# Gated latent cross-attention, then a top-four mixture-of-experts feed-forward layer

A Trainium2 kernel in raw Bass, and a series of changes to it. Each change is traced through the code, then its result is given.

The attention half takes sixteen heads in four groups of four, and each trip of `Fori(0, NQ)` first forms the rotated queries and, from them, `u_hi` and `u_lo`, then walks eight batches. In a batch the tensor engine computes scores into the three `bank_b` banks, the vector engine takes the row maximum, the scalar engine applies the exponential, gpsimd scales `probs` by `rinv`, and the tensor engine turns, attends and projects. Operands are split into high and low `F32R` parts, so that `three_pass` multiplies close to full precision. The second half routes tokens to experts, gathers 512 rows per item, runs the expert layers and adds the gated rows back by scatter. Ordering between engines is explicit: every buffer and PSUM bank is handed over by counting semaphores that run on across loop trips.

## The inputs

The reference program's inputs, by name, type and shape:

~~~text
x: float32 [8, 112, 512]
ctx_512: float32 [8, 375, 128]
g_xattn: float32 [1]
g_ffn: float32 [1]
L0_xattn_Wq: float32 [2048, 512]
L0_xattn_w_kc_q: float32 [16, 128, 384]
L0_xattn_w_kc_kv: float32 [16, 128, 128]
L0_xattn_W_qr: float32 [16, 384, 64]
L0_xattn_W_kr: float32 [16, 128, 64]
L0_xattn_Wo: float32 [512, 2048]
L0_ffn_router_w: float32 [512, 8]
L0_ffn_w1: float32 [8, 512, 1024]
L0_ffn_w2: float32 [8, 1024, 1024]
L0_ffn_w3: float32 [8, 1024, 512]
~~~

## The kernel

This version passes the check below. Parts that the changes do not touch are left out, as marked.

~~~python
from contextlib import ExitStack
import numpy as np
import concourse.bass as bass
from concourse import mybir
ALU = mybir.AluOpType
ACT = mybir.ActivationFunctionType
AX_X = mybir.AxisListType.X
F32 = mybir.dt.float32
F32R = mybir.dt.float32r
U32 = mybir.dt.uint32
P = 128
B, S, D = 8, 112, 512
L, DC = 375, 128
LC, LP = 3, 125
LE = 376
H, KH, DQ, R = 16, 128, 384, 64
HQ = 4
NQ = H // HQ
DK = D // P
QC = DQ // P
NC2 = 2
TC = B * S // NC2
EPS = 1e-5
def three_pass(mm, out, lhs_hi, lhs_lo, rhs_hi, rhs_lo, first, last):
    mm(out, lhs_hi, rhs_hi, start=first, stop=False)
    mm(out, lhs_hi, rhs_lo, start=False, stop=False)
    return mm(out, lhs_lo, rhs_hi, start=False, stop=last)
def build_attention(nc, io, keep):
    acc, ident, ffn_gate = keep["acc"], keep["ident"], keep["ffn_gate"]
    with ExitStack() as ctx:
        def sb(name, shape, dt=F32):
            return ctx.enter_context(nc.sbuf_tensor(name, shape, dt))
        def sem(name):
            return ctx.enter_context(nc.semaphore(name))
        def psum(name, shape):
            return ctx.enter_context(nc.psum_tensor(name, shape, F32))
# ... lines 37 to 65 left out
        xn = setup.enter_context(nc.sbuf_tensor("xn", [S, B, D], F32))
        kvr = setup.enter_context(nc.sbuf_tensor("kvr", [LP, B * LC, DC], F32))
        kv_raw = setup.enter_context(nc.sbuf_tensor("kv_raw", [LP, B * LC, DC], F32))
        kv_rot = setup.enter_context(nc.sbuf_tensor("kv_rot", [LP, B * LC, DC], F32))
        cos_k = setup.enter_context(nc.sbuf_tensor("cos_k", [LP, LC, DC], F32))
        sin_k = setup.enter_context(nc.sbuf_tensor("sin_k", [LP, LC, DC], F32))
# ... lines 72 to 81 left out
        qhk_hi = queries.enter_context(nc.sbuf_tensor("qhk_hi", [P, 2, TC], F32R))
        qhk_lo = queries.enter_context(nc.sbuf_tensor("qhk_lo", [P, 2, TC], F32R))
        roped = queries.enter_context(nc.sbuf_tensor("roped", [P, 2, QC, TC], F32))
        turned = queries.enter_context(nc.sbuf_tensor("turned", [P, 2, QC, TC], F32))
        g_mat = queries.enter_context(nc.sbuf_tensor("g_mat", [P, 2, QC, DC], F32))
# ... lines 87 to 129 left out
        u_hi_ready = sem("u_hi_ready")
        u_ready = sem("u_ready")
        sc_done = sem("sc_done")
        max_ready = sem("max_ready")
        exp_ready = sem("exp_ready")
        inv_ready = sem("inv_ready")
        prob_ready = sem("prob_ready")
        pT_done = sem("pT_done")
        pT_hi_ready = sem("pT_hi_ready")
        pT_ready = sem("pT_ready")
        cx_done = sem("cx_done")
        cx_hi_ready = sem("cx_hi_ready")
        cx_ready = sem("cx_ready")
        o_done = sem("o_done")
        acc_ready = sem("acc_ready")
        def latent_bank(c, i):
            return (bank_b + bank_q + bank_b[0:1])[QC * c + i]
        def score_bank(b, hh):
            return bank_b[(HQ * b + hh + 1) % 3]
        ROPE = [(0, 1, 2), (3, 4, 5, 6, 7)]
        KV_ORDER = (3, 4, 5, 6, 0, 1, 2, 7)
        def rope_context(engine, kind):
            half = DC // 2
            for n, b in enumerate(ROPE[kind]):
                at = slice(LC * b, LC * (b + 1))
                engine.tensor_tensor(kv_rot[:, at, 0:half], kv_raw[:, at, half:DC], sin_k[:, :, 0:half], ALU.mult).then_inc(rope_step[kind], 1)
                engine.tensor_tensor(kv_rot[:, at, half:DC], kv_raw[:, at, 0:half], sin_k[:, :, half:DC], ALU.mult).then_inc(rope_step[kind], 1)
                engine.tensor_tensor(kvr[:, at, :], kv_raw[:, at, :], cos_k[:], ALU.mult).then_inc(rope_step[kind], 1)
                engine.wait_ge(rope_step[kind], 3 * n + 3)
                engine.tensor_tensor(kvr[:, at, :], kvr[:, at, :], kv_rot[:, at, :], ALU.add).then_inc(kvr_ready[kind], 1)
        def wait_roped(engine, b):
            kind = 0 if b in ROPE[0] else 1
            engine.wait_ge(kvr_ready[kind], ROPE[kind].index(b) + 1)
        block = ctx.enter_context(nc.Block())
        HEAD_DMAS = 6 * 16
        @block.sync
        def _(sp):
            def load_head(h, s):
                for dst, name in ((wq_raw, "wq"), (wc_raw, "wc"), (wqr, "wqr"), (wkr, "wkr"), (wkv, "wkv"), (wo, "wo")):
                    sp.dma_start(dst[:, s], io[name][h]).then_inc(head_loaded[s], 16)
            for c in range(4):
                sp.dma_start(acc[:, 2 * c:2 * c + 2, :], io["x"].rearrange("(b s) d -> s b d", s=S)[:, 2 * c:2 * c + 2, :]).then_inc(x_loaded[c], 16)
            sp.dma_start(gate_col[:], io["g_xattn"].partition_broadcast(P)).then_inc(gate_loaded, 16)
            sp.dma_start(ffn_gate[:], io["g_ffn"].partition_broadcast(P)).then_inc(gate_loaded, 16)
            sp.dma_start(cos_k[:], io["cos_k"]).then_inc(kv_loaded, 16)
            sp.dma_start(sin_k[:], io["sin_k"]).then_inc(kv_loaded, 16)
            sp.dma_start(kv_raw[:].rearrange("p (b c) d -> p b c d", c=LC),
                         io["ctx"].rearrange("b (c p) d -> p b c d", p=LP)).then_inc(kv_loaded, 16)
            sp.dma_start(ident[:], io["ident"]).then_inc(ident_loaded, 16)
            load_head(0, 0)
            sp.dma_start(cos_q[:], io["cos_q"]).then_inc(const_loaded, 16)
            sp.dma_start(sin_q[:], io["sin_q"]).then_inc(const_loaded, 16)
            load_head(1, 1)
            with sp.Fori(0, H // 2 - 1) as i:
                for s in range(2):
                    sp.wait_ge(w_ready, 2 * (2 * i + s) + 2)
                    sp.sem_inc(w_slot_free, 1)
                    sp.wait_ge(gm_done, 2 * i + s + 1)
                    load_head(2 * i + s + 2, s)
        @block.gpsimd
        def _(pool):
            pool.memset(kvT_hi[:, :, L:LE].bitcast(F32), 0.0).then_inc(pad_ready, 1)
            pool.memset(kvT_lo[:, :, L:LE].bitcast(F32), 0.0).then_inc(pad_ready, 1)
            def low_part(h, s):
                pool.wait_ge(w_hi_ready, 2 * h + 1)
                pool.tensor_tensor(wq_lo[:, s], wq_raw[:, s], wq_hi[:, s].bitcast(F32), ALU.subtract).then_inc(w_ready, 1)
                pool.wait_ge(w_hi_ready, 2 * h + 2)
                pool.tensor_tensor(wc_lo[:, s], wc_raw[:, s], wc_hi[:, s].bitcast(F32), ALU.subtract).then_inc(w_ready, 1)
            pool.wait_ge(kv_loaded, 48)
            rope_context(nc.gpsimd, 1)
            pool.wait_ge(const_loaded, 32)
            with pool.Fori(0, NQ) as j:
                low_part(HQ * j, 0)
                low_part(HQ * j + 1, 1)
                for k in range(HQ):
                    for c in range(2):
                        for i in range(QC):
                            pool.wait_ge(swap_ready, QC * (2 * (HQ * j + k) + c) + i + 1)
                            v = turned[:, c, i, :].rearrange("p (b s) -> p b s", s=S)
                            pool.tensor_tensor(v, v, sin_q[:, i:i + 1, :].to_broadcast([P, B // 2, S]), ALU.mult).then_inc(sine_ready, 1)
                    if k + 2 < HQ:
                        low_part(HQ * j + k + 2, k % 2)
                for b in range(B):
                    for hh in range(HQ):
                        pool.wait_ge(inv_ready, HQ * (B * j + b) + hh + 1)
                        pool.tensor_tensor(probs[:, hh, :], probs[:, hh, :], rinv[:, hh:hh + 1].to_broadcast([S, L]), ALU.mult).then_inc(prob_ready, 1)
        @block.scalar
        def _(act):
            act.wait_ge(gate_loaded, 32)
# ... lines 219 to 223 left out
            for n in range(B):
                act.wait_ge(setup_T, n + 1)
                nc.scalar.activation(xnT_hi[:, :, n * S:(n + 1) * S], bank_b[n % 3][:, 0:DK * S].rearrange("p (k s) -> p k s", k=DK),
                                     ACT.Copy).then_inc(setup_hi, 1)
            for n, b in enumerate(KV_ORDER, B):
                at = slice(LC * b, LC * (b + 1))
                wait_roped(act, b)
                nc.scalar.activation(kvr_hi[:, at, :], kvr[:, at, :], ACT.Copy).then_inc(kvr_hi_ready, 1)
                act.wait_ge(setup_T, n + 1)
                nc.scalar.activation(kvT_hi[:, b, 0:L], bank_b[n % 3][:, 0:L], ACT.Copy).then_inc(setup_hi, 1)
            with act.Fori(0, NQ) as j:
                def g_and_m(k):
                    h = HQ * j + k
                    act.wait_ge(gm_done, h + 1)
                    if k >= 2:
                        act.wait_ge(u_done, 2 * (h - 2) + 2)
                    nc.scalar.activation(g_mat[:, k % 2, :, :], bank_g[0][:, 0:QC * DC].rearrange("p (c d) -> p c d", c=QC),
                                         ACT.Copy).then_inc(g_ready, 1)
                    nc.scalar.activation(m_hi[:, k, :], bank_m[:, :], ACT.Copy, scale=tanh_gate[:]).then_inc(m_hi_ready, 1)
                def q_high(k):
                    for c in range(2):
                        act.wait_ge(q_done, 2 * (HQ * j + k) + c + 1)
                        nc.scalar.activation(qhk_hi[:, c, :], bank_q[c][:, 0:TC], ACT.Copy).then_inc(q_hi_ready, 1)
                def u_high(k, c):
                    act.wait_ge(u_done, 2 * (HQ * j + k) + c + 1)
                    nc.scalar.activation(u_hi[:, k, c * TC:(c + 1) * TC], bank_g[1 - c][:, 0:TC], ACT.Copy).then_inc(u_hi_ready, 1)
                def exp(b, hh):
                    n = HQ * (B * j + b) + hh
                    act.wait_ge(max_ready, n + 1)
                    if b:
                        act.wait_ge(pT_done, n - HQ + 1)
                    nc.scalar.activation(probs[:, hh, :], score_bank(b, hh)[0:S, 0:L], ACT.Exp, bias=nmax[:, hh:hh + 1],
                                         accum_out=rowsum[:, hh:hh + 1]).then_inc(exp_ready, 1)
                def w_high(k):
                    t = k % 2
                    act.wait_ge(head_loaded[t], HEAD_DMAS * (2 * j + k // 2 + 1))
                    if k >= 2:
                        act.wait_ge(lat_done, 2 * QC * (HQ * j + k - 1))
                    nc.scalar.activation(wq_hi[:, t], wq_raw[:, t], ACT.Copy).then_inc(w_hi_ready, 1)
                    nc.scalar.activation(wc_hi[:, t], wc_raw[:, t], ACT.Copy).then_inc(w_hi_ready, 1)
                w_high(0)
                act.wait_ge(tanh_ready, 1)
                g_and_m(0)
                w_high(1)
                q_high(0)
                for k in range(HQ):
                    h = HQ * j + k
                    half = P // 2
                    for c in range(2):
                        for i in range(QC):
                            n = QC * (2 * h + c) + i
# ... lines 275 to 277 left out
                            lat = latent_bank(c, i)
                            nc.scalar.activation(turned[0:half, c, i, :], lat[half:P, 0:TC], ACT.Copy).then_inc(swap_half, 1)
                            nc.scalar.activation(turned[half:P, c, i, :], lat[0:half, 0:TC], ACT.Copy).then_inc(swap_ready, 1)
                    if k + 1 < HQ:
                        g_and_m(k + 1)
                        q_high(k + 1)
                        if k + 2 < HQ:
                            w_high(k + 2)
                        for c in range(2):
                            u_high(k, c)
                exp(0, 0)
                exp(0, 1)
                u_high(HQ - 1, 0)
                u_high(HQ - 1, 1)
                exp(0, 2)
                exp(0, 3)
                def context_hi(b):
                    g = B * j + b
                    act.wait_ge(cx_done, g + 1)
                    if b >= 2:
                        act.wait_ge(o_done, g - 1)
                    nc.scalar.activation(cx_hi[:, b % 2, :], bank_m[:, 0:HQ * S], ACT.Copy).then_inc(cx_hi_ready, 1)
                for b in range(B):
                    g = B * j + b
                    for hh in range(HQ):
                        n = HQ * g + hh
                        act.wait_ge(pT_done, n + 1)
                        if b >= 2 and hh == 0:
                            act.wait_ge(cx_done, g - 1)
                        nc.scalar.activation(pT_hi[:, b % 2, :, hh * S:(hh + 1) * S],
                                             bank_g[hh % 2][0:LP, 0:LC * S].rearrange("p (c s) -> p c s", c=LC), ACT.Copy).then_inc(pT_hi_ready, 1)
                        if b + 1 < B:
                            exp(b + 1, hh)
                    if b:
                        context_hi(b - 1)
                context_hi(B - 1)
        @block.vector
        def _(dve):
            dve.sem_inc(acc_ready, 1)
            nc.vector.memset(eps_col[:], EPS).then_inc(eps_ready, 1)
            for b in range(B):
                dve.wait_ge(x_loaded[b // 2], 16)
                nc.vector.bn_stats(stats[:, b, :], acc[:, b, :]).then_inc(stats_ready, 1)
            for b in range(B):
                dve.wait_ge(stats_ready, b + 1)
                nc.vector.bn_aggr(mean_var[:, b, :], stats[:, b, :]).then_inc(mv_ready, 1)
            dve.wait_ge(std_ready, 1)
            nc.vector.reciprocal(rstd[:], rstd[:]).then_inc(rstd_ready, 1)
            dve.wait_ge(rstd_ready, 1)
            for b in range(B):
                nc.vector.tensor_scalar(xn[:, b, :], acc[:, b, :], mean_var[:, b, 0:1], rstd[:, b:b + 1],
                                        ALU.subtract, ALU.mult).then_inc(xn_ready, 1)
            for n in range(B):
                dve.wait_ge(setup_hi, n + 1)
                nc.vector.tensor_tensor(xnT_lo[:, :, n * S:(n + 1) * S], bank_b[n % 3][:, 0:DK * S].rearrange("p (k s) -> p k s", k=DK),
                                        xnT_hi[:, :, n * S:(n + 1) * S].bitcast(F32), ALU.subtract).then_inc(setup_lo, 1)
            dve.wait_ge(kv_loaded, 48)
            rope_context(nc.vector, 0)
# ... lines 336 to 345 left out
            with dve.Fori(0, NQ) as j:
                def m_low(k):
                    dve.wait_ge(m_hi_ready, HQ * j + k + 1)
                    nc.vector.scalar_tensor_tensor(out=m_lo[:, k, :], in0=bank_m[:, :], scalar=tanh_gate[:], in1=m_hi[:, k, :].bitcast(F32),
                                                   op0=ALU.mult, op1=ALU.subtract).then_inc(m_ready, 1)
                def q_low(k):
                    for c in range(2):
                        dve.wait_ge(q_hi_ready, 2 * (HQ * j + k) + c + 1)
                        nc.vector.tensor_tensor(qhk_lo[:, c, :], bank_q[c][:, 0:TC], qhk_hi[:, c, :].bitcast(F32), ALU.subtract).then_inc(q_ready, 1)
                def cosine_part(k, c, i):
                    n = QC * (2 * (HQ * j + k) + c) + i
                    dve.wait_ge(swap_ready, n + 1)
                    nc.vector.tensor_tensor(roped[:, c, i, :].rearrange("p (b s) -> p b s", s=S),
                                            latent_bank(c, i)[:, 0:TC].rearrange("p (b s) -> p b s", s=S),
                                            cos_q[:, i:i + 1, :].to_broadcast([P, B // 2, S]), ALU.mult).then_inc(cosine_ready, 1)
                def add_sine(k, c, i):
                    n = QC * (2 * (HQ * j + k) + c) + i
                    dve.wait_ge(cosine_ready, n + 1)
                    dve.wait_ge(sine_ready, n + 1)
                    nc.vector.tensor_tensor(roped[:, c, i, :], roped[:, c, i, :], turned[:, c, i, :], ALU.add).then_inc(rope_ready, 1)
                def u_low(k, c):
                    dve.wait_ge(u_hi_ready, 2 * (HQ * j + k) + c + 1)
                    nc.vector.tensor_tensor(u_lo[:, k, c * TC:(c + 1) * TC], bank_g[1 - c][:, 0:TC], u_hi[:, k, c * TC:(c + 1) * TC].bitcast(F32),
                                            ALU.subtract).then_inc(u_ready, 1)
                def row_max(b, hh):
                    n = HQ * (B * j + b) + hh
                    dve.wait_ge(sc_done, n + 1)
                    nc.vector.tensor_reduce(nmax[:, hh:hh + 1], score_bank(b, hh)[0:S, 0:L], AX_X, ALU.max,
                                            negate=True).then_inc(max_ready, 1)
                def invert_sum(b, hh):
                    n = HQ * (B * j + b) + hh
                    dve.wait_ge(exp_ready, n + 1)
                    nc.vector.reciprocal(rinv[:, hh:hh + 1], rowsum[:, hh:hh + 1]).then_inc(inv_ready, 1)
                def accumulate(b):
                    g = B * j + b
                    dve.wait_ge(o_done, g + 1)
                    nc.vector.tensor_tensor(acc[:, b, :], bank_q[b % 2][0:S, :], acc[:, b, :], ALU.add).then_inc(acc_ready, 1)
                def context_lo(b):
                    dve.wait_ge(cx_hi_ready, B * j + b + 1)
                    nc.vector.tensor_tensor(cx_lo[:, b % 2, :], bank_m[:, 0:HQ * S], cx_hi[:, b % 2, :].bitcast(F32),
                                            ALU.subtract).then_inc(cx_ready, 1)
                m_low(0)
                q_low(0)
# ... lines 389 to 398 left out
                        add_sine(k, 1, i)
                    if k + 1 < HQ:
                        m_low(k + 1)
                        q_low(k + 1)
                        for c in range(2):
                            u_low(k, c)
                invert_sum(0, 0)
                invert_sum(0, 1)
                u_low(HQ - 1, 0)
                u_low(HQ - 1, 1)
                row_max(0, 2)
                row_max(0, 3)
                invert_sum(0, 2)
                invert_sum(0, 3)
                for b in range(B):
                    g = B * j + b
                    for hh in range(HQ):
                        n = HQ * g + hh
                        if b + 1 < B:
                            row_max(b + 1, hh)
                        dve.wait_ge(pT_hi_ready, n + 1)
                        nc.vector.tensor_tensor(pT_lo[:, b % 2, :, hh * S:(hh + 1) * S],
                                                bank_g[hh % 2][0:LP, 0:LC * S].rearrange("p (c s) -> p c s", c=LC),
                                                pT_hi[:, b % 2, :, hh * S:(hh + 1) * S].bitcast(F32), ALU.subtract).then_inc(pT_ready, 1)
                        if b + 1 < B:
                            invert_sum(b + 1, hh)
                        if b >= 3 and hh == 0:
                            accumulate(b - 3)
                    if b:
                        context_lo(b - 1)
                accumulate(B - 3)
                context_lo(B - 1)
                accumulate(B - 2)
                accumulate(B - 1)
        @block.tensor
        def _(pe):
# ... lines 435 to 451 left out
            with pe.Fori(0, NQ) as j:
                def g_and_m(k):
                    h = HQ * j + k
                    s = k % 2
                    pe.wait_ge(head_loaded[s], HEAD_DMAS * (2 * j + k // 2 + 1))
                    if k == 1:
                        pe.wait_ge(g_ready, h)
                    elif k:
                        pe.wait_ge(u_ready, 2 * (h - 1))
                    for c in range(QC):
                        mm(bank_g[0][:, c * DC:(c + 1) * DC], wqr[:, s, c * P:(c + 1) * P], wkr[:, s, :], start=True, stop=True)
                    if k:
                        pe.wait_ge(m_ready, h)
                    mm(bank_m[:, :], wkv[:, s, :], wo[:, s, :], start=True, stop=True).then_inc(gm_done, 1)
# ... lines 466 to 488 left out
                def score_query(k, c):
                    h = HQ * j + k
                    m = 2 * h + c
                    if c == 0:
                        pe.wait_ge(g_ready, h + 1)
                        if k:
                            pe.wait_ge(u_ready, m - 1)
                    elif k + 1 < HQ:
                        pe.wait_ge(g_ready, h + 2)
                    else:
                        pe.wait_ge(u_ready, m - 1)
                    for i in range(QC):
                        pe.wait_ge(rope_ready, QC * m + i + 1)
                        last = mm(bank_g[1 - c][:, 0:TC], g_mat[:, k % 2, i, :], roped[:, c, i, :], start=(i == 0), stop=(i == QC - 1))
                    last.then_inc(u_done, 1)
                def scores(b, hh):
                    n = HQ * (B * j + b) + hh
                    if HQ * b + hh >= 3:
                        pe.wait_ge(exp_ready, n - 2)
                    at = slice(b * S, (b + 1) * S)
                    three_pass(mm, score_bank(b, hh)[0:S, 0:LE], u_hi[:, hh, at], u_lo[:, hh, at], kvT_hi[:, b, :], kvT_lo[:, b, :],
                               True, True).then_inc(sc_done, 1)
# ... lines 511 to 520 left out
                last_h = HQ * j + HQ - 1
                pe.wait_ge(cosine_ready, 2 * QC * last_h + 2)
                scores(0, 0)
                pe.wait_ge(cosine_ready, 2 * QC * last_h + 3)
                scores(0, 1)
                score_query(HQ - 1, 0)
                score_query(HQ - 1, 1)
                scores(0, 2)
                pe.wait_ge(u_ready, 2 * last_h + 1)
                scores(0, 3)
                def turn(b, hh):
                    n = HQ * (B * j + b) + hh
                    pe.wait_ge(prob_ready, n + 1)
                    if HQ * b + hh >= 2:
                        pe.wait_ge(pT_ready, n - 1)
                    for c in range(LC):
                        last = nc.tensor.transpose(bank_g[hh % 2][0:LP, c * S:(c + 1) * S], probs[:, hh, c * LP:(c + 1) * LP], ident[0:S, 0:S])
                    last.then_inc(pT_done, 1)
                def attend(b, c):
                    g = B * j + b
                    if c == 0:
                        pe.wait_ge(pT_ready, HQ * g + HQ)
                        if b:
                            pe.wait_ge(cx_ready, g)
                    last = three_pass(mm, bank_m[:, 0:HQ * S], kvr_hi[:, LC * b + c, :], kvr_lo[:, LC * b + c, :],
                                      pT_hi[:, b % 2, c, :], pT_lo[:, b % 2, c, :], c == 0, c == LC - 1)
                    if c == LC - 1:
                        last.then_inc(cx_done, 1)
                def project(b, hh):
                    g = B * j + b
                    if hh == 0:
                        pe.wait_ge(cx_ready, g + 1)
                        if b >= 2:
                            pe.wait_ge(acc_ready, g)
                    at = slice(hh * S, (hh + 1) * S)
                    last = three_pass(mm, bank_q[b % 2][0:S, :], cx_hi[:, b % 2, at], cx_lo[:, b % 2, at], m_hi[:, hh, :], m_lo[:, hh, :],
                                      hh == 0, hh == HQ - 1)
                    if hh == HQ - 1:
                        last.then_inc(o_done, 1)
                pe.wait_ge(u_ready, 2 * HQ * j + 2 * HQ)
                pe.wait_ge(m_ready, HQ * j + HQ)
                pe.wait_ge(kvr_lo_ready, 1)
                for b in range(B):
                    for hh in range(HQ):
                        turn(b, hh)
                        if b + 1 < B:
                            scores(b + 1, hh)
                        if b and hh:
                            attend(b - 1, hh - 1)
                        if b >= 2 and hh:
                            project(b - 2, hh - 1)
                    if b >= 2:
                        project(b - 2, HQ - 1)
                for hh in range(HQ):
                    project(B - 2, hh)
                    if hh < LC:
                        attend(B - 1, hh)
                for hh in range(HQ):
                    project(B - 1, hh)
E = 8
TOPK = 4
FI = 1024
FK = FI // P
CAP = 512
BLK = CAP // P
MAXOVF = TOPK * B * S // (CAP + 1)
NI = E + MAXOVF
NIT = 16
UNIT = 1024
NU = 16
RAW = 4
HOT = 3
AHEAD = 4
RING = 8
ROWS = B * S + CAP
def build_experts(nc, io, out, keep):
    acc, ident, ffn_gate = keep["acc"], keep["ident"], keep["ffn_gate"]
    assert B * S <= 2 * CAP
    with ExitStack() as ctx:
        def sb(name, shape, dt=F32):
            return ctx.enter_context(nc.sbuf_tensor(name, shape, dt))
        def sem(name):
            return ctx.enter_context(nc.semaphore(name))
        def psum(name, shape):
            return ctx.enter_context(nc.psum_tensor(name, shape, F32))
        xn_rows = nc.dram_tensor("xn_rows", [ROWS, D], F32, kind="Internal").ap()
# ... lines 607 to 612 left out
        w_lo = sb("w_lo", [P, RING, UNIT], F32R)
        iota = sb("iota", [S, CAP])
        pad_row = sb("pad_row", [P, BLK])
        pos_tab = sb("pos_tab", [S, NIT, B])
        row_tab = sb("row_tab", [S, NIT, B, 4], F32R)
        experts = sb("experts", [1, NIT], mybir.dt.int32)
        n_items = sb("n_items", [1, 1], mybir.dt.int32)
        idx_next = sb("idx_next", [P, BLK], U32)
        idx = sb("idx", [P, BLK], U32)
        gate_next = sb("gate_next", [P, BLK])
        gate = sb("gate", [P, BLK])
        lists = sb("lists", [P, BLK, 4])
        row_f = sb("row_f", [P, BLK])
        routing = ExitStack()
        def rb(name, shape, dt=F32):
            return routing.enter_context(nc.sbuf_tensor(name, shape, dt))
# ... lines 629 to 655 left out
        ovf = rb("ovf", [P, E])
        ovf_pair = rb("ovf_pair", [P, E, E])
        ovf_at = rb("ovf_at", [P, E])
        n_ovf = rb("n_ovf", [P, 1])
        sel = rb("sel", [P, E, E])
        items_f = rb("items_f", [P, NIT])
        gate_ovf = rb("gate_ovf", [S, E, B])
        routing.close()
        onehot = sb("onehot", [S, HOT, CAP], F32R)
        xg = sb("xg", [P, BLK, D])
        xT_hi = sb("xT_hi", [P, DK, CAP], F32R)
        xT_lo = sb("xT_lo", [P, DK, CAP], F32R)
        h_full = sb("h_full", [P, 2, CAP])
# ... lines 669 to 710 left out
        def turn_bank(n, i):
            return bank_y[i] if isinstance(n, int) else bank_t
        block = ctx.enter_context(nc.Block())
        TURN_H = (14, 15)
        TURN_W = (12, 13)
        LAG = 2
        def unit_of(m):
            return m // 2 if m < FK else m - FK + 4
        def items_count(eng):
            eng.wait_ge(tables_ready, 2)
            return eng.value_load(n_items[0:1, 0:1], min_val=E, max_val=NI)
        @block.sync
        def _(sp):
            def load(e, u):
                sp.dma_start(raw[:, u % RAW, :], io["units"][bass.ds(e, 1), u].rearrange("e p n -> (e p) n")).then_inc(raw_loaded[u % RAW], 16)
            for dst, name in ((router, "router"), (before, "before"), (upper, "upper"), (ones, "ones"), (token_row, "token_row"),
                              (expert_id, "expert_id"), (pad_row, "pad_row")):
                sp.dma_start(dst[:], io[name]).then_inc(route_loaded, 16)
            sp.dma_start(iota[:], io["iota"].partition_broadcast(S)).then_inc(route_loaded, 16)
            for u in range(AHEAD):
                load(0, u)
            sp.dma_start(sum_rows[0:B * S, :].rearrange("(b s) d -> s b d", s=S), acc[:]).then_inc(rows_stored, 16)
            sp.wait_ge(zeros_ready, 1)
            for rows in (xn_rows, sum_rows):
                sp.dma_start(rows[B * S:ROWS, :].rearrange("(i p) d -> p i d", p=P), zeros[:].unsqueeze(1).to_broadcast([P, BLK, D])).then_inc(rows_stored, 16)
            sp.wait_ge(xn2_ready, B)
            sp.dma_start(xn_rows[0:B * S, :].rearrange("(b s) d -> s b d", s=S), xn2[:]).then_inc(rows_stored, 16)
            items = items_count(sp)
            with sp.Fori(0, items) as w:
                e = sp.value_load(experts[0:1, bass.ds(w, 1)], min_val=0, max_val=E - 1)
                for u in range(NU - AHEAD):
                    sp.wait_ge(unit_lo, NU * w + u + 1)
                    sp.sem_inc(load_begins, 1)
                    load(e, u + AHEAD)
                e = sp.value_load(experts[0:1, bass.ds(w + 1, 1)], min_val=0, max_val=E - 1)
                for u in range(NU - AHEAD, NU):
                    sp.wait_ge(unit_lo, NU * w + u + 1)
                    sp.sem_inc(load_begins, 1)
                    load(e, u + AHEAD - NU)
            sp.wait_ge(rows_stored, 64)
            sp.wait_ge(y_free, items + 1)
            sp.sem_inc(load_begins, 1)
        @block.gpsimd
        def _(pool):
            pool.memset(zeros[:], 0.0).then_inc(zeros_ready, 1)
            pool.sem_inc(y_free, 1)
            for u in range(AHEAD):
                pool.wait_ge(unit_hi, u + 1)
                pool.tensor_tensor(w_lo[:, u, :], raw[:, u, :], w_hi[:, u, :].bitcast(F32), ALU.subtract).then_inc(unit_lo, 1)
            pool.wait_ge(rows_stored, 64)
            def gather(n):
                pool.wait_ge(idx_ready, n + 1)
                pool.sem_inc(gather_begins, 1)
                for i in range(BLK):
                    pool.indirect_dma_start(xg[:, i, :], None, xn_rows, bass.IndirectOffsetOnAxis(ap=idx_next[:, i:i + 1], axis=0)).then_inc(gathered[i], 16)
            gather(0)
            items = items_count(pool)
            with pool.Fori(0, items) as w:
                gather(w + 1)
                pool.wait_ge(y_ready, BLK * w + BLK)
                pool.sem_inc(scatter_begins, 1)
                for i in range(BLK):
                    pool.indirect_dma_start(sum_rows, bass.IndirectOffsetOnAxis(ap=idx[:, i:i + 1], axis=0), y_sb[:, i, :], None,
                                            compute_op=ALU.add).then_inc(scattered, 16)
                pool.wait_ge(scattered, 16 * BLK * (w + 1))
                pool.sem_inc(y_free, 1)
        @block.scalar
        def _(act):
            act.wait_ge(eps2_ready, 1)
            for half in (slice(0, B // 2), slice(B // 2, B)):
                act.wait_ge(mv2_ready, half.stop)
                nc.scalar.activation(rstd[:, half], mean_var[:, half, 1], ACT.Sqrt, bias=eps_col[0:S]).then_inc(std2_ready, 1)
            def unit(w, u):
                act.wait_ge(raw_loaded[u % RAW], 16 * ((NU // RAW) * w + u // RAW + 1))
                if AHEAD <= u < RING - 1:
                    act.wait_ge(unit_used, (AHEAD - 1) * w + u - AHEAD + 1)
                elif u == RING - 1:
                    act.wait_ge(y_done, BLK * w + BLK)
                elif RING <= u < RING + 4:
                    act.wait_ge(h_done, 2 * FK * w + 2 * (u - RING) + 2)
                elif u >= RING + 4:
                    act.wait_ge(h_done, 2 * FK * w + FK + u - RING - 4 + 1)
                nc.scalar.activation(w_hi[:, u % RING, :], raw[:, u % RAW, :], ACT.Copy).then_inc(unit_hi, 1)
            def turned(n, i):
                act.wait_ge(xT_done, BLK * n + i + 1)
                nc.scalar.activation(xT_hi[:, :, i * P:(i + 1) * P], turn_bank(n, i)[:, :].rearrange("p (k s) -> p k s", k=DK), ACT.Copy).then_inc(xT_hi_ready, 1)
            for b in range(B):
                act.wait_ge(xn2T_done, b + 1)
                nc.scalar.activation(xn2T[:, :, b * S:(b + 1) * S], bank_h[b % 3][:, 0:DK * S].rearrange("p (k s) -> p k s", k=DK),
                                     ACT.Copy).then_inc(xn2T_ready, 1)
                if b % 2:
                    unit(0, b // 2)
            act.wait_ge(shifted_ready, 1)
            nc.scalar.activation(prob[:], prob[:], ACT.Exp).then_inc(exp2_ready, 1)
            for i in range(BLK):
                turned(0, i)
            items = items_count(act)
            with act.Fori(0, items) as w:
                for m in range(2 * FK):
                    n = 2 * FK * w + m
                    act.wait_ge(h_done, n + 1)
                    if m >= 2:
                        act.wait_ge(h_ready, n - 1)
                    nc.scalar.activation(h_full[:, m % 2, :], bank_h[m % 3][:, :], ACT.Silu)
                    nc.scalar.activation(h_hi[m // FK][:, m % FK, :], bank_h[m % 3][:, :], ACT.Silu).then_inc(h_hi_ready, 1)
                    if m >= FK or m % 2:
                        unit(w, AHEAD + unit_of(m))
                    if m in TURN_H:
                        turned(w + 1, TURN_H.index(m))
                for u in range(NU - 4, NU):
                    unit(w, AHEAD + u)
                    if u in TURN_W:
                        turned(w + 1, len(TURN_H) + TURN_W.index(u))
                act.wait_ge(cur_ready, w + 1)
                for i in range(BLK):
                    act.wait_ge(y_done, BLK * w + i + 1 + BLK)
                    if i == 0:
                        act.wait_ge(y_free, w + 1)
                    nc.scalar.activation(y_sb[:, i, :], bank_y[i][:, :], ACT.Copy, scale=gate[:, i:i + 1]).then_inc(y_ready, 1)
        @block.vector
        def _(dve):
            v = nc.vector
            steps = [0]
            def then(ins):
                steps[0] += 1
                ins.then_inc(route_step, 1)
                dve.wait_ge(route_step, steps[0])
            v.memset(eps_col[:], EPS).then_inc(eps2_ready, 1)
            for h, half in enumerate((range(0, B // 2), range(B // 2, B))):
# ... lines 840 to 847 left out
                for b in half:
                    v.tensor_scalar(xn2[:, b, :], acc[:, b, :], mean_var[:, b, 0:1], rstd[:, b:b + 1], ALU.subtract, ALU.mult).then_inc(xn2_ready, 1)
            dve.wait_ge(route_loaded, 16 * 8)
            v.tensor_copy(upper_r[:], upper[:])
# ... lines 852 to 884 left out
            def unit(w, u):
                dve.wait_ge(unit_hi, NU * w + u + 1)
                v.tensor_tensor(w_lo[:, u % RING, :], raw[:, u % RAW, :], w_hi[:, u % RING, :].bitcast(F32), ALU.subtract).then_inc(unit_lo, 1)
            def hot(n, b):
                dve.wait_ge(hot_used, B * n + b + 1)
                v.tensor_scalar(onehot[:, b % HOT, :], iota[:], pos_tab[:, bass.ds(n, 1), b], None, ALU.is_equal).then_inc(hot_ready, 1)
# ... lines 891 to 900 left out
            def turned(n, i):
                dve.wait_ge(xT_hi_ready, BLK * n + i + 1)
                at = slice(i * P, (i + 1) * P)
                v.tensor_tensor(xT_lo[:, :, at], turn_bank(n, i)[:, :].rearrange("p (k s) -> p k s", k=DK), xT_hi[:, :, at].bitcast(F32),
                                ALU.subtract).then_inc(xT_ready, 1)
# ... lines 906 to 922 left out
            v.tensor_reduce(items_f[0:S, E:2 * E], ovf_pair[0:S], AX_X, ALU.add)
            v.tensor_scalar(pos_tab[:, E:2 * E, :], rank[:].rearrange("s b q -> s q b"), -1.0 - CAP, None, ALU.add)
            then(v.tensor_scalar(n_items[:], n_ovf[0:1, :], float(E), None, ALU.add))
            v.tensor_copy(experts[:], items_f[0:1, :])
            then(v.tensor_reduce(gate_ovf[:].rearrange("s q b -> s b q"), pair2[:], AX_X, ALU.add))
            then(v.tensor_copy(row_tab[:, E:2 * E, :, 2], gate_ovf[:]))
            v.tensor_tensor(row_tab[:, E:2 * E, :, 3], gate_ovf[:], row_tab[:, E:2 * E, :, 2].bitcast(F32), ALU.subtract).then_inc(tables_ready, 1)
            for i in range(BLK):
                turned(0, i)
            dve.wait_ge(unit_lo, AHEAD)
            items = items_count(dve)
            with dve.Fori(0, items) as w:
                for m in range(2 * FK):
                    dve.wait_ge(h_hi_ready, 2 * FK * w + m + 1)
                    v.tensor_tensor(h_lo[m // FK][:, m % FK, :], h_full[:, m % 2, :], h_hi[m // FK][:, m % FK, :].bitcast(F32),
                                    ALU.subtract).then_inc(h_ready, 1)
                    if m >= FK or m % 2:
                        unit(w, AHEAD + unit_of(m))
                    if m == FK // 2:
                        dve.wait_ge(y_free, w + 1)
                        dve.wait_ge(list_step, 4 * w + 4)
                        v.tensor_copy(idx[:], idx_next[:])
                        v.tensor_copy(gate[:], gate_next[:]).then_inc(cur_ready, 1)
                    if m < B:
                        hot(w + 1, m)
                    if m == B + LAG:
                        dve.wait_ge(cur_ready, w + 1)
                        make_list(w + 1)
                    if m in TURN_H:
# ... lines 952 to 959 left out
            def logits_of(b):
                pe.wait_ge(xn2T_ready, b + 1)
                for k in range(DK):
                    last = mm(bank_t[0:S, b * E:(b + 1) * E], xn2T[:, k, b * S:(b + 1) * S], router[:, k, :], start=(k == 0), stop=(k == DK - 1))
                return last
# ... lines 965 to 992 left out
            def turn(n, i):
                if i and turn_bank(n, i) is bank_t:
                    pe.wait_ge(xT_ready, BLK * n + i)
                pe.wait_ge(gathered[i], 16 * (n + 1))
                for k in range(DK):
                    last = nc.tensor.transpose(turn_bank(n, i)[:, k * P:(k + 1) * P], xg[:, i, k * P:(k + 1) * P], ident[:])
                last.then_inc(xT_done, 1)
# ... lines 1000 to 1045 left out
def rope_tables(length, dim):
    inv = (np.float32(1.0) / np.float32(10000.0) ** (np.arange(0, dim, 2, dtype=np.float32) / np.float32(dim))).astype(np.float32)
    f = np.arange(length, dtype=np.float32)[:, None] * inv[None, :]
    return np.repeat(np.cos(f), 2, axis=-1), np.repeat(np.sin(f), 2, axis=-1)
def latent_order():
    lower = np.arange(DQ // 2).reshape(QC, P // 2)
    return np.concatenate([lower, lower + DQ // 2], axis=1).reshape(-1)
# ... lines 1053 to 1086 left out
def program(nc, io, out):
    with nc.sbuf_tensor("acc", [S, B, D], F32) as acc, nc.sbuf_tensor("ident", [P, P], F32) as ident, \
            nc.sbuf_tensor("ffn_gate", [P, 1], F32) as ffn_gate:
        keep = {"acc": acc, "ident": ident, "ffn_gate": ffn_gate}
        build_attention(nc, io, keep)
        build_experts(nc, io, out, keep)
def kernel(**inputs):
# ... lines 1094 to 1098 left out
    for name, a in (layouts(x) | constants()).items():
        arrays["in_" + name] = np.ascontiguousarray(a)
        io[name] = nc.dram_tensor("in_" + name, a.shape, F32, kind="ExternalInput").ap()
    out = nc.dram_tensor("out_x", [ROWS, D], F32, kind="ExternalOutput").ap()
# ... lines 1103 to 1106 left out
~~~

## The check

Each version is built for the chip and then run in the instruction-level simulator with its race detector on. The run must end, and the outputs must be finite and agree with the reference within bounds. A version can fail by a data race (a PSUM bank conflict among them), a semaphore race, a deadlock, NaN or inf, wrong values, a read of memory that it has not written, or a refusal by the build. The simulator fills memory that was never written with NaN and refuses most reads of bytes that still belong to an earlier tile.

## Change 1, to the kernel above

This one passes the check and is taken as given; some later changes start from it.

~~~diff
--- before.py
+++ after.py
@@ -133,6 +133,7 @@
         max_ready = sem("max_ready")
         exp_ready = sem("exp_ready")
         inv_ready = sem("inv_ready")
+        first_prob_ready = sem("first_prob_ready")
         prob_ready = sem("prob_ready")
         pT_done = sem("pT_done")
         pT_hi_ready = sem("pT_hi_ready")
@@ -209,7 +210,7 @@
                             pool.tensor_tensor(v, v, sin_q[:, i:i + 1, :].to_broadcast([P, B // 2, S]), ALU.mult).then_inc(sine_ready, 1)
                     if k + 2 < HQ:
                         low_part(HQ * j + k + 2, k % 2)
-                for b in range(B):
+                for b in range(1, B):
                     for hh in range(HQ):
                         pool.wait_ge(inv_ready, HQ * (B * j + b) + hh + 1)
                         pool.tensor_tensor(probs[:, hh, :], probs[:, hh, :], rinv[:, hh:hh + 1].to_broadcast([S, L]), ALU.mult).then_inc(prob_ready, 1)
@@ -264,8 +265,8 @@
                 w_high(0)
                 act.wait_ge(tanh_ready, 1)
                 g_and_m(0)
+                q_high(0)
                 w_high(1)
-                q_high(0)
                 for k in range(HQ):
                     h = HQ * j + k
                     half = P // 2
@@ -288,8 +289,8 @@
                 exp(0, 0)
                 exp(0, 1)
                 u_high(HQ - 1, 0)
+                exp(0, 2)
                 u_high(HQ - 1, 1)
-                exp(0, 2)
                 exp(0, 3)
                 def context_hi(b):
                     g = B * j + b
@@ -308,8 +309,8 @@
                                              bank_g[hh % 2][0:LP, 0:LC * S].rearrange("p (c s) -> p c s", c=LC), ACT.Copy).then_inc(pT_hi_ready, 1)
                         if b + 1 < B:
                             exp(b + 1, hh)
-                    if b:
-                        context_hi(b - 1)
+                        if b and hh == LC - 1:
+                            context_hi(b - 1)
                 context_hi(B - 1)
         @block.vector
         def _(dve):
@@ -372,10 +373,13 @@
                     dve.wait_ge(sc_done, n + 1)
                     nc.vector.tensor_reduce(nmax[:, hh:hh + 1], score_bank(b, hh)[0:S, 0:L], AX_X, ALU.max,
                                             negate=True).then_inc(max_ready, 1)
-                def invert_sum(b, hh):
+                def normalise(b, hh):
                     n = HQ * (B * j + b) + hh
                     dve.wait_ge(exp_ready, n + 1)
                     nc.vector.reciprocal(rinv[:, hh:hh + 1], rowsum[:, hh:hh + 1]).then_inc(inv_ready, 1)
+                    if b == 0:
+                        dve.wait_ge(inv_ready, n + 1)
+                        nc.vector.tensor_scalar(probs[:, hh, :], probs[:, hh, :], rinv[:, hh:hh + 1], None, ALU.mult).then_inc(first_prob_ready, 1)
                 def accumulate(b):
                     g = B * j + b
                     dve.wait_ge(o_done, g + 1)
@@ -402,18 +406,20 @@
                         q_low(k + 1)
                         for c in range(2):
                             u_low(k, c)
-                invert_sum(0, 0)
-                invert_sum(0, 1)
+                normalise(0, 0)
+                normalise(0, 1)
                 u_low(HQ - 1, 0)
+                row_max(0, 2)
+                normalise(0, 2)
                 u_low(HQ - 1, 1)
-                row_max(0, 2)
                 row_max(0, 3)
-                invert_sum(0, 2)
-                invert_sum(0, 3)
+                normalise(0, 3)
                 for b in range(B):
                     g = B * j + b
                     for hh in range(HQ):
                         n = HQ * g + hh
+                        if b and hh == LC:
+                            context_lo(b - 1)
                         if b + 1 < B:
                             row_max(b + 1, hh)
                         dve.wait_ge(pT_hi_ready, n + 1)
@@ -421,11 +427,9 @@
                                                 bank_g[hh % 2][0:LP, 0:LC * S].rearrange("p (c s) -> p c s", c=LC),
                                                 pT_hi[:, b % 2, :, hh * S:(hh + 1) * S].bitcast(F32), ALU.subtract).then_inc(pT_ready, 1)
                         if b + 1 < B:
-                            invert_sum(b + 1, hh)
+                            normalise(b + 1, hh)
                         if b >= 3 and hh == 0:
                             accumulate(b - 3)
-                    if b:
-                        context_lo(b - 1)
                 accumulate(B - 3)
                 context_lo(B - 1)
                 accumulate(B - 2)
@@ -524,13 +528,17 @@
                 pe.wait_ge(cosine_ready, 2 * QC * last_h + 3)
                 scores(0, 1)
                 score_query(HQ - 1, 0)
+                pe.wait_ge(cosine_ready, 2 * QC * (last_h + 1))
+                scores(0, 2)
                 score_query(HQ - 1, 1)
-                scores(0, 2)
                 pe.wait_ge(u_ready, 2 * last_h + 1)
                 scores(0, 3)
                 def turn(b, hh):
                     n = HQ * (B * j + b) + hh
-                    pe.wait_ge(prob_ready, n + 1)
+                    if b:
+                        pe.wait_ge(prob_ready, HQ * ((B - 1) * j + b - 1) + hh + 1)
+                    else:
+                        pe.wait_ge(first_prob_ready, HQ * j + hh + 1)
                     if HQ * b + hh >= 2:
                         pe.wait_ge(pT_ready, n - 1)
                     for c in range(LC):
@@ -565,12 +573,10 @@
                         turn(b, hh)
                         if b + 1 < B:
                             scores(b + 1, hh)
-                        if b and hh:
-                            attend(b - 1, hh - 1)
-                        if b >= 2 and hh:
-                            project(b - 2, hh - 1)
-                    if b >= 2:
-                        project(b - 2, HQ - 1)
+                        if b and hh < LC:
+                            attend(b - 1, hh)
+                        if b >= 2:
+                            project(b - 2, hh)
                 for hh in range(HQ):
                     project(B - 2, hh)
                     if hh < LC:
~~~

## Change 2, on top of change 1

~~~diff
--- before.py
+++ after.py
@@ -528,9 +528,8 @@
                 pe.wait_ge(cosine_ready, 2 * QC * last_h + 3)
                 scores(0, 1)
                 score_query(HQ - 1, 0)
-                pe.wait_ge(cosine_ready, 2 * QC * (last_h + 1))
+                score_query(HQ - 1, 1)
                 scores(0, 2)
-                score_query(HQ - 1, 1)
                 pe.wait_ge(u_ready, 2 * last_h + 1)
                 scores(0, 3)
                 def turn(b, hh):
~~~

This change issues `scores(0, 2)` after `score_query(HQ - 1, 1)` and drops the `cosine_ready` wait that stood before it. Two things are to be checked: whether the remaining waits order the last read of `latent_bank(1, 2)` before `scores(0, 2)` writes `bank_b[0]`, and whether `score_query(HQ - 1, 1)` can finish while the scalar engine holds `u_high(HQ - 1, 1)` behind `exp(0, 2)`.

`score_query(HQ - 1, 1)` has m = 2·`last_h` + 1 and waits for `rope_ready` up to `QC * m + i + 1`, which at i = 2 is 6·`last_h` + 6. That increment comes from `add_sine(k, 1, 2)`, which waits for `cosine_ready` at the same number, and `cosine_part(k, 1, 2)` waited for the `swap_ready` of its `turned` copies. On the first trip the number is 24. The tensor engine passes this wait before it issues `scores(0, 2)`, so the last read of `bank_b[0]` is ordered without the dropped wait.

`score_query(HQ - 1, 1)` overwrites `bank_g[0]` and waits for `u_ready` at m − 1 = 2·`last_h`, 6 on the first trip. `u_low(2, 1)` gives that count, in the k = 2 step on the vector engine, and its `u_high(2, 1)` is equally early. Nothing there needs `u_high(HQ - 1, 1)`.

`scores(0, 2)` then feeds `row_max(0, 2)`, which stands before `u_low(HQ - 1, 1)`. `exp(0, 2)` follows, and `u_high(HQ - 1, 1)` finds its `u_done` already counted. `turn(0, 0)` rewrites `bank_g[0]` only after `u_ready` reaches 8.

Verdict: it passes the check.

Result: the version passed the check.

## Change 3, on top of change 1

~~~diff
--- before.py
+++ after.py
@@ -535,10 +535,7 @@
                 scores(0, 3)
                 def turn(b, hh):
                     n = HQ * (B * j + b) + hh
-                    if b:
-                        pe.wait_ge(prob_ready, HQ * ((B - 1) * j + b - 1) + hh + 1)
-                    else:
-                        pe.wait_ge(first_prob_ready, HQ * j + hh + 1)
+                    pe.wait_ge(prob_ready, n + 1)
                     if HQ * b + hh >= 2:
                         pe.wait_ge(pT_ready, n - 1)
                     for c in range(LC):
@@ -573,10 +570,12 @@
                         turn(b, hh)
                         if b + 1 < B:
                             scores(b + 1, hh)
-                        if b and hh < LC:
-                            attend(b - 1, hh)
-                        if b >= 2:
-                            project(b - 2, hh)
+                        if b and hh:
+                            attend(b - 1, hh - 1)
+                        if b >= 2 and hh:
+                            project(b - 2, hh - 1)
+                    if b >= 2:
+                        project(b - 2, HQ - 1)
                 for hh in range(HQ):
                     project(B - 2, hh)
                     if hh < LC:
~~~

This change makes `turn` wait on `prob_ready` at `n + 1` for every batch and issues `attend` and `project` one `hh` step later in the tensor engine's loop. Two things are to be checked: whether the gpsimd loop over `range(1, B)` lets `prob_ready` reach each count `turn` awaits, and whether `attend(b - 1, LC - 1)` can run while `context_hi(b - 1)` waits on `cx_done`.

In the version it starts from, the gpsimd loop is `range(1, B)`, so its first scaling on trip 0 is b = 1, hh = 0, behind `pool.wait_ge(inv_ready, HQ * (B * j + b) + hh + 1)`, a count of 5. `normalise(0, 0)` to `normalise(0, 3)` give 4. The fifth comes from `normalise(1, 0)`, which the vector engine issues after `row_max(1, 0)`. That waits for `sc_done` at 5, while batch 0 has given 4, and `scores(1, 0)` stands behind `turn(0, 0)`. `turn(0, 0)` now waits for `prob_ready` at 1, which only gpsimd raises. Tensor waits for gpsimd, gpsimd for vector, vector for tensor: a deadlock.

A second fault lies in the totals: 28 increments per trip against counts up to 32. The circle is met first, at n = 0.

`attend(b - 1, LC - 1)` now stands at hh = 3, behind `turn(b, 3)`, whose `pT_ready` wait needs only the evacuation of `(b, 1)`, issued before `context_hi(b - 1)` at hh = 2. That move closes no circle, but the tensor engine never reaches it.

Verdict: it deadlocks.

Result: the version deadlocked.

~~~text
DeadlockException: Deadlock detected!
simulate(): machine quiescent with 16 timeline(s) still parked — deadlock:
  Core 0: PE waits for PL, PL waits for DVE, DVE waits for PE.
  The program has branches, so an instruction said to be still to come may never run.
  Core 0: PE is stuck at I-2429 (Matmult, kernel.py:542): prob_ready (Sem151) is 0 and must be >= 1. PL I-362 (TensorTensor, kernel.py:216) would add 1, but PL is stuck at it; 27 more instructions would add to it.
  Core 0: PL is stuck at I-362 (TensorTenso
~~~

## Change 4, to the kernel above

~~~diff
--- before.py
+++ after.py
@@ -583,6 +583,7 @@
 FK = FI // P
 CAP = 512
 BLK = CAP // P
+WIDTHS = tuple(range(CAP - P, CAP + 1, 32))
 MAXOVF = TOPK * B * S // (CAP + 1)
 NI = E + MAXOVF
 NIT = 16
@@ -595,7 +596,7 @@
 ROWS = B * S + CAP
 def build_experts(nc, io, out, keep):
     acc, ident, ffn_gate = keep["acc"], keep["ident"], keep["ffn_gate"]
-    assert B * S <= 2 * CAP
+    assert B * S <= CAP + WIDTHS[0]
     with ExitStack() as ctx:
         def sb(name, shape, dt=F32):
             return ctx.enter_context(nc.sbuf_tensor(name, shape, dt))
@@ -616,6 +617,7 @@
         pos_tab = sb("pos_tab", [S, NIT, B])
         row_tab = sb("row_tab", [S, NIT, B, 4], F32R)
         experts = sb("experts", [1, NIT], mybir.dt.int32)
+        width_no = sb("width_no", [1, NIT], mybir.dt.int32)
         n_items = sb("n_items", [1, 1], mybir.dt.int32)
         idx_next = sb("idx_next", [P, BLK], U32)
         idx = sb("idx", [P, BLK], U32)
@@ -659,6 +661,7 @@
         n_ovf = rb("n_ovf", [P, 1])
         sel = rb("sel", [P, E, E])
         items_f = rb("items_f", [P, NIT])
+        width_f = rb("width_f", [1, E])
         gate_ovf = rb("gate_ovf", [S, E, B])
         routing.close()
         onehot = sb("onehot", [S, HOT, CAP], F32R)
@@ -719,6 +722,17 @@
         def items_count(eng):
             eng.wait_ge(tables_ready, 2)
             return eng.value_load(n_items[0:1, 0:1], min_val=E, max_val=NI)
+        def by_width(eng, w, layers):
+            no = eng.value_load(width_no[0:1, bass.ds(w, 1)], min_val=0, max_val=len(WIDTHS) - 1)
+            def choose(at):
+                if at == 0:
+                    layers(WIDTHS[0])
+                    return
+                with eng.If(no > at - 1):
+                    layers(WIDTHS[at])
+                with eng.Else():
+                    choose(at - 1)
+            choose(len(WIDTHS) - 1)
         @block.sync
         def _(sp):
             def load(e, u):
@@ -730,7 +744,7 @@
             for u in range(AHEAD):
                 load(0, u)
             sp.dma_start(sum_rows[0:B * S, :].rearrange("(b s) d -> s b d", s=S), acc[:]).then_inc(rows_stored, 16)
-            sp.wait_ge(zeros_ready, 1)
+            sp.wait_ge(zeros_ready, 2)
             for rows in (xn_rows, sum_rows):
                 sp.dma_start(rows[B * S:ROWS, :].rearrange("(i p) d -> p i d", p=P), zeros[:].unsqueeze(1).to_broadcast([P, BLK, D])).then_inc(rows_stored, 16)
             sp.wait_ge(xn2_ready, B)
@@ -753,6 +767,7 @@
         @block.gpsimd
         def _(pool):
             pool.memset(zeros[:], 0.0).then_inc(zeros_ready, 1)
+            pool.memset(y_sb[:, BLK - 1, :], 0.0).then_inc(zeros_ready, 1)
             pool.sem_inc(y_free, 1)
             for u in range(AHEAD):
                 pool.wait_ge(unit_hi, u + 1)
@@ -806,27 +821,32 @@
                 turned(0, i)
             items = items_count(act)
             with act.Fori(0, items) as w:
-                for m in range(2 * FK):
-                    n = 2 * FK * w + m
-                    act.wait_ge(h_done, n + 1)
-                    if m >= 2:
-                        act.wait_ge(h_ready, n - 1)
-                    nc.scalar.activation(h_full[:, m % 2, :], bank_h[m % 3][:, :], ACT.Silu)
-                    nc.scalar.activation(h_hi[m // FK][:, m % FK, :], bank_h[m % 3][:, :], ACT.Silu).then_inc(h_hi_ready, 1)
-                    if m >= FK or m % 2:
-                        unit(w, AHEAD + unit_of(m))
-                    if m in TURN_H:
-                        turned(w + 1, TURN_H.index(m))
-                for u in range(NU - 4, NU):
-                    unit(w, AHEAD + u)
-                    if u in TURN_W:
-                        turned(w + 1, len(TURN_H) + TURN_W.index(u))
-                act.wait_ge(cur_ready, w + 1)
-                for i in range(BLK):
-                    act.wait_ge(y_done, BLK * w + i + 1 + BLK)
-                    if i == 0:
-                        act.wait_ge(y_free, w + 1)
-                    nc.scalar.activation(y_sb[:, i, :], bank_y[i][:, :], ACT.Copy, scale=gate[:, i:i + 1]).then_inc(y_ready, 1)
+                def layers(width):
+                    for m in range(2 * FK):
+                        n = 2 * FK * w + m
+                        act.wait_ge(h_done, n + 1)
+                        if m >= 2:
+                            act.wait_ge(h_ready, n - 1)
+                        nc.scalar.activation(h_full[:, m % 2, 0:width], bank_h[m % 3][:, 0:width], ACT.Silu)
+                        nc.scalar.activation(h_hi[m // FK][:, m % FK, 0:width], bank_h[m % 3][:, 0:width], ACT.Silu).then_inc(h_hi_ready, 1)
+                        if m >= FK or m % 2:
+                            unit(w, AHEAD + unit_of(m))
+                        if m in TURN_H:
+                            turned(w + 1, TURN_H.index(m))
+                    for u in range(NU - 4, NU):
+                        unit(w, AHEAD + u)
+                        if u in TURN_W:
+                            turned(w + 1, len(TURN_H) + TURN_W.index(u))
+                    act.wait_ge(cur_ready, w + 1)
+                    blocks = -(-width // P)
+                    for i in range(blocks):
+                        act.wait_ge(y_done, BLK * w + i + 1 + BLK)
+                        if i == 0:
+                            act.wait_ge(y_free, w + 1)
+                        rows = min(P, width - i * P)
+                        nc.scalar.activation(y_sb[0:rows, i, :], bank_y[i][0:rows, :], ACT.Copy,
+                                             scale=gate[0:rows, i:i + 1]).then_inc(y_ready, 1 if i < blocks - 1 else BLK - i)
+                by_width(act, w, layers)
         @block.vector
         def _(dve):
             v = nc.vector
~~~

This change makes the scalar engine's expert layers branch on a width loaded from the new `width_no`, limits its activations to that width, and zeroes the last block of `y_sb`. Two things are to be checked: whether `width_no` holds written values before `by_width` loads from it, and whether the columns of `h_full` and `h_hi` beyond `width` are valid wherever other engines still read them.

`width_no` is a name this diff creates, so the lines it does not touch cannot refer to it. In the diff it occurs twice: the declaration `sb("width_no", [1, NIT], mybir.dt.int32)` and the `eng.value_load(width_no[0:1, bass.ds(w, 1)], ...)` in `by_width`. No instruction writes it; `width_f` is declared and never used. `items_count(act)` waits for `tables_ready` at 2, which orders writes of the tables, but there is no write of `width_no` to order. `program` runs `build_attention` first, and its buffers are released before `build_experts` allocates, so these bytes are left over from before. The scalar engine's first trip loads them, and the read is refused. A chip would branch on leftover bits.

The vector engine still reads `h_full[:, m % 2, :]` and the whole of each `h_hi` row, 512 columns, while the scalar engine writes `0:width`, with `WIDTHS` 384 to 512. If the first item is narrower than 512, no earlier item has written the remaining columns. That second gap lies inside `layers`, behind the load, so the load of `width_no` breaks first.

Verdict: it reads memory that it has not written, or goes out of bounds.

Result: the version read memory that it had not written, or went out of bounds.

~~~text
RuntimeError: Attempt to read data for sbuf tensor width_no (id: 64) accessed memory that's potentially conflicting with
  - wc_raw (line 32, 
~~~

## Change 5, to the kernel above

~~~diff
--- before.py
+++ after.py
@@ -133,6 +133,7 @@
         max_ready = sem("max_ready")
         exp_ready = sem("exp_ready")
         inv_ready = sem("inv_ready")
+        first_prob_ready = sem("first_prob_ready")
         prob_ready = sem("prob_ready")
         pT_done = sem("pT_done")
         pT_hi_ready = sem("pT_hi_ready")
@@ -209,7 +210,7 @@
                             pool.tensor_tensor(v, v, sin_q[:, i:i + 1, :].to_broadcast([P, B // 2, S]), ALU.mult).then_inc(sine_ready, 1)
                     if k + 2 < HQ:
                         low_part(HQ * j + k + 2, k % 2)
-                for b in range(B):
+                for b in range(1, B):
                     for hh in range(HQ):
                         pool.wait_ge(inv_ready, HQ * (B * j + b) + hh + 1)
                         pool.tensor_tensor(probs[:, hh, :], probs[:, hh, :], rinv[:, hh:hh + 1].to_broadcast([S, L]), ALU.mult).then_inc(prob_ready, 1)
~~~

This change declares the semaphore `first_prob_ready` and starts the gpsimd loop that scales `probs` by `rinv` at batch 1 instead of batch 0. Two things are to be checked: whether the scaling of `probs` by `rinv` for batch 0 still happens before `turn` transposes it, and whether `prob_ready` reaches the count `n + 1` that each `turn` awaits.

The gpsimd loop multiplied `probs[:, hh, :]` by `rinv` for eight batches of four heads. The diff removes the four products of batch 0 and adds only the declaration of `first_prob_ready`, and `invert_sum` writes `rinv` but not `probs`. Batch 0 would therefore reach `turn` as unscaled exponentials. This is a fault of values, but `turn(0, 0)` must first get past its wait.

`turn(0, 0)` on the first trip has n = 0 and waits for `prob_ready` at 1. The first product that raises it is now b = 1, hh = 0, which waits for `inv_ready` at 4·1 + 0 + 1 = 5. `invert_sum(0, 0)` to `invert_sum(0, 3)` give 4, and the fifth is `invert_sum(1, 0)`. The vector engine issues that one after `row_max(1, 0)`, which waits for `sc_done` at 5.

Batch 0's scores give 4, and `scores(1, 0)` comes after `turn(0, 0)` in the tensor engine's stream. Tensor waits for gpsimd, gpsimd for vector and vector for tensor, so nothing moves. The totals could not match either: 28 increments per trip stand against 32 turns.

Verdict: it deadlocks.

Result: the version deadlocked.

~~~text
DeadlockException: Deadlock detected!
simulate(): machine quiescent with 16 timeline(s) still parked — deadlock:
  Core 0: PE waits for PL, PL waits for DVE, DVE waits for PE.
  The program has branches, so an instruction said to be still to come may never run.
  Core 0: PE is stuck at I-2418 (Matmult, kernel.py:538): prob_ready (Sem151) is 0 and must be >= 1. PL I-362 (TensorTensor, kernel.py:216) would add 1, but PL is stuck at it; 27 more instructions would add to it.
  Core 0: PL is stuck at I-362 (TensorTenso
~~~
